# Order of the reciprocal-deviation steps on GpSimd for groups 1 to 15, in the interleaved attention and FFN schedule

A Trainium2 kernel in raw Bass, reviewed for correctness before it was run.

## The reference

~~~python
import numpy as np
import jax
import jax.numpy as jnp
def _softmax(x, axis=-1):
    return jax.nn.softmax(x, axis=axis)
def _gelu(x):
    return jax.nn.gelu(x, approximate=True)
def _silu(x):
    return jax.nn.silu(x)
def _sigmoid(x):
    return jax.nn.sigmoid(x)
def _layernorm(x, axis=-1, eps=1e-05):
    m = jnp.mean(x, axis=axis, keepdims=True)
    v = jnp.var(x, axis=axis, keepdims=True)
    return (x - m) / jnp.sqrt(v + eps)
def _scatter_add(tgt, idx, src, axis=0):
    return tgt.at[idx].add(src)
def _segment_sum(src, seg, n):
    return jax.ops.segment_sum(src, seg, n)
kernel_name = 'mk_flamingo_gated_d1_seqx_r4_f0c29f'
def setup_inputs(seed: int=0):
    np.random.seed(seed)
    _w = jnp.asarray
    def _rec_inputs():
        import jax
        import jax.numpy as jnp
        _rk = jax.random.key(seed)
        x = 7.22e-05 + 1 * jax.random.normal(jax.random.fold_in(_rk, 1), (64, 128, 512), jnp.float32)
        _lenS = 128 - jax.random.randint(jax.random.fold_in(_rk, 7), (64,), 0, max(1, 128 // 4) + 1, jnp.int32)
        _lenS2 = 128 - jax.random.randint(jax.random.fold_in(_rk, 8), (64,), 0, max(1, 128 // 4) + 1, jnp.int32)
        _ctx_2048P = jax.random.normal(jax.random.fold_in(_rk, 11), (64, 16, 512), jnp.float32)
        _ctx_2048c = jax.random.dirichlet(jax.random.fold_in(_rk, 511), 0.3 * jnp.ones((16,), jnp.float32), (64, 128))
        _ctx_2048t = jnp.einsum('bsk,bkd->bsd', _ctx_2048c, _ctx_2048P)
        _ctx_2048t = _ctx_2048t * jax.lax.rsqrt(jnp.mean(jnp.square(_ctx_2048t)) + 1e-12) * 0.953939
        ctx_2048 = 4.13588e-05 + 0.999923 * (_ctx_2048t + 0.3 * jax.random.normal(jax.random.fold_in(_rk, 611), (64, 128, 512), jnp.float32))
        _g = jax.random.normal(jax.random.fold_in(_rk, 9001), (2, 1), jnp.float32)
        _g = jnp.sign(_g) * jnp.maximum(jnp.abs(_g), 1.0) + (_g == 0) * 1.0
        g_xattn = _g[0]
        g_ffn = _g[1]
        return (x, ctx_2048, g_xattn, g_ffn)
    x, ctx_2048, g_xattn, g_ffn = _rec_inputs()
    def _L0_xattn_setup():
        import jax, jax.numpy as jnp
        import numpy as np
        B, S, DIM, HD = (4, 256, 512, 128)
        H = DIM // HD
        GN_EPS = 0.001
        def _decay_masks(n_heads, seq_len):
            gam = 1.0 - 2.0 ** (-5.0 - jnp.arange(n_heads, dtype=jnp.float32))
            idx = jnp.arange(seq_len, dtype=jnp.float32)
            expo = idx[None, :] - idx[:, None]
            D = jnp.where(expo[None, :, :] <= 0, gam[:, None, None] ** expo[None, :, :], 0.0)
            return D / jnp.sqrt(D.sum(axis=-1))[:, None, :]
        key = jax.random.key(seed)
        ks = jax.random.split(key, 8)
        x = jax.random.normal(ks[0], (B, S, DIM), dtype=jnp.float32)
        k = jax.random.normal(ks[1], (B, S, DIM), dtype=jnp.float32)
        v = jax.random.normal(ks[2], (B, S, DIM), dtype=jnp.float32)
        Wh = jax.random.normal(ks[3], (H, HD, HD), dtype=jnp.float32) / np.sqrt(HD)
        wg_w = jax.random.normal(ks[4], (DIM, DIM), dtype=jnp.float32) / np.sqrt(DIM)
        wo_w = jax.random.normal(ks[5], (DIM, DIM), dtype=jnp.float32) / np.sqrt(DIM)
        gn_gamma = jnp.ones((DIM,), dtype=jnp.float32)
        gn_beta = jnp.zeros((DIM,), dtype=jnp.float32)
        return {'x': x, 'k': k, 'v': v, 'Wh': Wh, 'wg_w': wg_w, 'wo_w': wo_w, 'gn_gamma': gn_gamma, 'gn_beta': gn_beta}
    _L0_xattn_all = _L0_xattn_setup()
    _L0_xattn_in = {k: v for k, v in _L0_xattn_all.items() if k in ('Wh', 'wg_w', 'wo_w', 'gn_gamma', 'gn_beta')}
    del _L0_xattn_all
    def _L0_ffn_setup():
        import jax, jax.numpy as jnp
        import numpy as np
        HIDDEN = 512
        INTER = 1408
        B, S = (2, 512)
        def _ternary(key, shape):
            return jax.random.randint(key, shape, -1, 2).astype(jnp.float32)
        key = jax.random.key(seed)
        ks = jax.random.split(key, 7)
        x = jax.random.normal(ks[0], (B, S, HIDDEN), dtype=jnp.float32)
        gate_w = _ternary(ks[1], (INTER, HIDDEN))
        up_w = _ternary(ks[2], (INTER, HIDDEN))
        down_w = _ternary(ks[3], (HIDDEN, INTER))
        gate_s = jax.random.uniform(ks[4], (INTER,), minval=0.01, maxval=0.1, dtype=jnp.float32)
        up_s = jax.random.uniform(ks[5], (INTER,), minval=0.01, maxval=0.1, dtype=jnp.float32)
        down_s = jax.random.uniform(ks[6], (HIDDEN,), minval=0.01, maxval=0.1, dtype=jnp.float32)
        return {'x': x, 'gate_w': gate_w, 'up_w': up_w, 'down_w': down_w, 'gate_s': gate_s, 'up_s': up_s, 'down_s': down_s}
    _L0_ffn_all = _L0_ffn_setup()
    _L0_ffn_in = {k: v for k, v in _L0_ffn_all.items() if k in ('gate_w', 'up_w', 'down_w', 'gate_s', 'up_s', 'down_s')}
    del _L0_ffn_all
    return {'x': x, 'ctx_2048': ctx_2048, 'g_xattn': g_xattn, 'g_ffn': g_ffn, 'L0_xattn_Wh': _L0_xattn_in['Wh'], 'L0_xattn_wg_w': _L0_xattn_in['wg_w'], 'L0_xattn_wo_w': _L0_xattn_in['wo_w'], 'L0_xattn_gn_gamma': _L0_xattn_in['gn_gamma'], 'L0_xattn_gn_beta': _L0_xattn_in['gn_beta'], 'L0_ffn_gate_w': _L0_ffn_in['gate_w'], 'L0_ffn_up_w': _L0_ffn_in['up_w'], 'L0_ffn_down_w': _L0_ffn_in['down_w'], 'L0_ffn_gate_s': _L0_ffn_in['gate_s'], 'L0_ffn_up_s': _L0_ffn_in['up_s'], 'L0_ffn_down_s': _L0_ffn_in['down_s']}
def reference(x, ctx_2048, g_xattn, g_ffn, L0_xattn_Wh, L0_xattn_wg_w, L0_xattn_wo_w, L0_xattn_gn_gamma, L0_xattn_gn_beta, L0_ffn_gate_w, L0_ffn_up_w, L0_ffn_down_w, L0_ffn_gate_s, L0_ffn_up_s, L0_ffn_down_s):
    import jax
    import jax.numpy as jnp
    def _L0_xattn_ref(x, k, v, Wh, wg_w, wo_w, gn_gamma, gn_beta):
        import jax, jax.numpy as jnp
        import numpy as np
        B, S, DIM, HD = (4, 256, 512, 128)
        H = DIM // HD
        GN_EPS = 0.001
        def _decay_masks(n_heads, seq_len):
            gam = 1.0 - 2.0 ** (-5.0 - jnp.arange(n_heads, dtype=jnp.float32))
            idx = jnp.arange(seq_len, dtype=jnp.float32)
            expo = idx[None, :] - idx[:, None]
            D = jnp.where(expo[None, :, :] <= 0, gam[:, None, None] ** expo[None, :, :], 0.0)
            return D / jnp.sqrt(D.sum(axis=-1))[:, None, :]
        b, s, dim = x.shape
        h, hd, _ = Wh.shape
        xh = x.reshape(b, s, h, hd)
        kh = k.reshape(b, s, h, hd)
        vh = v.reshape(b, s, h, hd)
        Q = jnp.einsum('bshd,hde->bshe', xh, Wh)
        K = jnp.einsum('bshd,hde->bshe', kh, Wh)
        V = jnp.einsum('bshd,hde->bshe', vh, Wh)
        scores = jnp.einsum('bshe,bthe->bhst', Q, K) / jnp.sqrt(jnp.float32(hd))
        Dn = _decay_masks(h, s)
        masked = scores * Dn[None, :, :, :]
        A = jnp.maximum(jnp.abs(masked.sum(axis=0)), 1.0)
        O = jnp.einsum('hst,bthe->bshe', A, V).reshape(b, s, dim)
        mu = O.mean(axis=-1, keepdims=True)
        var = O.var(axis=-1, keepdims=True)
        Y = (O - mu) / jnp.sqrt(var + GN_EPS) * gn_gamma + gn_beta
        W = jax.nn.relu(x @ wg_w)
        return W * Y @ wo_w
    def _L0_ffn_ref(x, gate_w, up_w, down_w, gate_s, up_s, down_s):
        import jax, jax.numpy as jnp
        import numpy as np
        HIDDEN = 512
        INTER = 1408
        B, S = (2, 512)
        def _ternary(key, shape):
            return jax.random.randint(key, shape, -1, 2).astype(jnp.float32)
        b, s, h = x.shape
        xf = x.reshape(b * s, h)
        g = jnp.einsum('th,ih->ti', xf, gate_w) * gate_s
        u = jnp.einsum('th,ih->ti', xf, up_w) * up_s
        hdn = jax.nn.silu(g) * u
        out = jnp.einsum('ti,hi->th', hdn, down_w) * down_s
        return out.reshape(b, s, -1)
    x = x + jnp.tanh(g_xattn[0]) * _L0_xattn_ref(_layernorm(x, axis=-1), ctx_2048, ctx_2048, L0_xattn_Wh, L0_xattn_wg_w, L0_xattn_wo_w, L0_xattn_gn_gamma, L0_xattn_gn_beta)
    x = x + jnp.tanh(g_ffn[0]) * _L0_ffn_ref(_layernorm(x, axis=-1), L0_ffn_gate_w, L0_ffn_up_w, L0_ffn_down_w, L0_ffn_gate_s, L0_ffn_up_s, L0_ffn_down_s)
    return x
_drawn_inputs = setup_inputs
def setup_inputs(seed=0):
    import zlib
    import numpy as np
    out = dict(_drawn_inputs(seed))
    spreads = {'L0_xattn_gn_gamma': (1.0, 0.2), 'L0_xattn_gn_beta': (0.0, 0.1)}
    factors = {}
    for name, (base, spread) in spreads.items():
        noise = np.random.default_rng([zlib.crc32(name.encode()), seed]).standard_normal(out[name].shape)
        drawn = base * np.exp(spread * noise) if base else spread * noise
        out[name] = jnp.asarray(drawn.astype(out[name].dtype))
    for name, factor in factors.items():
        out[name] = (out[name] * factor).astype(out[name].dtype)
    return out
~~~

## The kernel before

This version deadlocked:

~~~text
DeadlockException: Deadlock detected!
simulate(): machine quiescent with 51 timeline(s) still parked — deadlock:
  core 0 I-10976: parked on DeviceAcquire { device: Engine { engine: PE, component: WAIT_STAGE }, role: OTHER, parts: DeviceParts { mask: 65535, mode: 0 } }
  core 0 I-10976: parked on SemWait { wait: SyncWait { sync_type: semaphore, id: 227, ant_name: Some("s_h"), wait_mode: sem_ge_imm, wait_value: Some(5), wait_reg: None }, receive_overhead_ns: 29 }
  core 0 I-10977: parked on DeviceAcquire { device: Engine { engine: PE, component: WAIT_STAGE }, role: OTHER, parts: DeviceParts { mask: 65535, mode: 0 } }
  core 0 I-10978: parked on DeviceAcquire { device: Engine { engine: PE, component: WAIT_STAGE }, role: OTHER, parts: DeviceParts { mask: 65535, mode: 0 } }
  core 0 I-10979: parked on DeviceAcquire { device: Engine { engine: PE, component: WAIT_STAGE }, role: OTHER, parts: DeviceParts { mask: 65535, mode: 0 } }
  core 0 I-10980: parked on DeviceAcquire { device: Engine { engine: PE, component: WAIT_STAGE }, role: OTHER, parts: DeviceParts { mask: 65535, mode: 0 } }
  core 0 I-10981: parked on DeviceAcquire { device: Engine { engine: PE, component: WAIT_STAGE }, role: OTHER, parts: DeviceParts { mask: 65535, mode: 0 } }
  core 0 I-10982: parked on DeviceAcquire { device: Engine { engine: PE, component: WAIT_STAGE }, role: OTHER, parts: DeviceParts { mask: 65535, mode: 0 } }
[cut]
~~~

Parts that the change does not touch are left out, as marked.

~~~python
import numpy as np
import concourse.bass as bass
from concourse import mybir
from contextlib import ExitStack
B, S, D, H, HD, NI = 64, 128, 512, 4, 128, 11
INTER = NI * 128
NG = B // 4
LATE = B - 4
SEMAPHORES = (
    ["xf", "eye", "whr", "whr2", "wgr", "cols", "rows", "dec", "wor", "wor3", "dld", "outb", "lowld", "vld"]
    + [f"{name}{i}" for name in ("xl", "xa", "out") for i in range(4)]
    + [f"{name}{i}" for name in ("ct", "vst", "wst", "wl", "wys", "wyl", "x2s", "x2l") for i in range(2)]
    + [f"scr{c}" for c in range(12)] + [f"wld{c}" for c in range(8)]
    + ["ones", "eps", "rs", "rs2", "cthi", "ctlo"]
    + ["G", "tbx", "tbw", "tb2", "z", "v", "w", "lows", "o", "wo", "gm", "um", "dn"]
    + ["tbxh", "tbwh", "tb2h", "Ghi", "whhi", "cthf", "zhi", "wghi", "vev", "wev", "vhi", "wohi", "tg", "si", "hhi"]
    + ["st", "mv", "xn", "tbxe", "tbwe", "tb2e", "Glo", "whlo", "ctlf", "zlo", "wglo", "acc", "and", "low", "lowm"]
    + ["ad", "ahi", "alo", "flag", "vlo", "wolo", "y1", "y2", "wy", "wyb", "x2b", "x1", "st2", "mv2", "xn2", "ds", "h", "hlo"]
    + ["oe", "of"])
class Program:
    def __init__(self, engine, s):
        self.engine, self.s, self.seen = engine, s, {}
# ... lines 23 to 34 left out
def gated_layer(nc, x, ctx_t, wh, wh_t, wg, wo, gate_t, up_t, down_t, cols, rows, decay, eye, out):
    f32, f32r, u32, i32 = mybir.dt.float32, mybir.dt.float32r, mybir.dt.uint32, mybir.dt.int32
    ALU = mybir.AluOpType
    ACT = mybir.ActivationFunctionType
    AX = mybir.AxisListType
    stack = ExitStack()
    with stack:
        def sb(name, shape, dt=f32):
            return stack.enter_context(nc.sbuf_tensor(name, shape, dt))
# ... lines 44 to 101 left out
        ps = [stack.enter_context(nc.psum_tensor(f"ps{i}", [128, 4, 2, 128], f32)) for i in range(2)]
        banks = [p[:, 2 * i:2 * i + 2, :, :].rearrange("p a b n -> p (a b n)") for p in ps for i in range(2)]
        po = stack.enter_context(nc.psum_tensor("po", [128, 2, 2, 256], f32))
        ptb = stack.enter_context(nc.psum_tensor("ptb", [128, 4, 128], f32))
        pyb = stack.enter_context(nc.psum_tensor("pyb", [128, 512], f32))
        pz = [po[:, i, :, :].rearrange("p a n -> p (a n)") for i in range(2)]
        v_s = nc.dram_tensor("v_scratch", [128, B, D], f32, kind="Internal").ap()
        w_s = nc.dram_tensor("w_scratch", [128, B, D], f32, kind="Internal").ap()
        gate_s = nc.dram_tensor("gate_scratch", [D, INTER], f32, kind="Internal").ap()
        up_s = nc.dram_tensor("up_scratch", [D, INTER], f32, kind="Internal").ap()
        down_s = nc.dram_tensor("down_scratch", [INTER, D], f32, kind="Internal").ap()
        wy_s = [nc.dram_tensor(f"wy_scratch{i}", [2, 128, D], f32, kind="Internal").ap() for i in range(2)]
        x2_s = [nc.dram_tensor(f"x2_scratch{i}", [2, 128, D], f32, kind="Internal").ap() for i in range(2)]
# ... lines 115 to 148 left out
        s = {name: stack.enter_context(nc.semaphore(f"s_{name}")) for name in SEMAPHORES}
# ... lines 150 to 691 left out
                if not more:
                    v_acc(4 * g + 2)
                    v_lo(0)
                    v_acc(4 * g + 3)
                    break
                xt_lo(n + 1)
                norm(n + 2)
                if n + 3 < B:
                    stats(n + 3)
                v_acc(4 * g + 2)
                xt_lo(n + 2)
                norm(n + 3)
                if 2 <= g < 14:
                    low_bits(g - 2, 0)
                if n + 4 < B:
                    stats(n + 4)
                v_acc(4 * g + 3)
                xt_lo(n + 3)
                if n + 4 < B:
                    norm(n + 4)
                if n + 5 < B:
                    stats(n + 5)
                if 2 <= g < 14:
                    low_bits(g - 2, 1)
                if g == NG - 2:
                    p.wait_ge("low", 24)
                    e.tensor_reduce(lowm[:, :], low[:, :], AX.X, ALU.max).then_inc(s["lowm"])
            p.wait_ge("acc", B)
            p.wait_ge("dec", 16)
            p.wait_ge("xn", B)
            e.tensor_tensor(xr[:, 7, :].rearrange("p (h n) -> p h n", h=4), acc,
                            xr[:, 3, :].rearrange("p (h n) -> p h n", h=4), ALU.mult).then_inc(s["ad"])
            p.wait_ge("ad", 1)
            e.scalar_tensor_tensor(xr[:, 7, :], xr[:, 7, :], -1.0, xr[:, 7, :], ALU.mult, ALU.max).then_inc(s["ad"])
            p.wait_ge("ad", 2)
            e.tensor_scalar(a_sb[0][:, :], xr[:, 7, :], 1.0, None, ALU.max).then_inc(s["ahi"])
            p.wait_ge("ahi", 1)
            e.scalar_tensor_tensor(a_sb[1][:, :], xr[:, 7, :], 1.0, f(a_sb[0][:, :]), ALU.max,
                                   ALU.subtract).then_inc(s["alo"])
            p.wait_ge("lows", 1)
            e.tensor_copy(flag[:, :], ptb[0:1, 0, 0:1]).then_inc(s["flag"])
            wo_lo(0)
            wo_lo(1)
            v_lo(1)
            y_stats(0)
            y_stats(1)
            y_scaled(0)
            y_second(0)
            y_scaled(1)
            wo_lo(2)
            wo_lo(3)
            y_second(1)
            wy_lo(0)
            y_stats(2)
            y_stats(3)
            y_scaled(2)
            wy_lo(1)
            y_second(2)
            x1(0)
            y_scaled(3)
            wy_lo(2)
            y_second(3)
            stats2(0)
            x1(1)
            wy_lo(3)
            norm2(0)
            stats2(1)
            x1(2)
            norm2(1)
            stats2(2)
            x2_lo(0)
            x1(3)
            norm2(2)
            stats2(3)
            x2_lo(1)
            norm2(3)
            v_lo(2)
            x2_lo(2)
            x2_lo(3)
            p.wait_ge("rows", 16)
            p.wait_ge("tg", 1)
            e.tensor_scalar(ds, ds, tg[:, 1:2], None, ALU.mult).then_inc(s["ds"])
            for g in range(NG):
                nxt = g + 1 < NG
                a, q = 4 * (g + 1), 2 * (g + 1)
                for step in range(15):
                    if nxt and step == 0 and g == 0:
                        y_stats(a)
                        y_scaled(a)
                        y_stats(a + 1)
                        y_scaled(a + 1)
                        v_lo(q + 1)
                    if step == 0 and g:
                        finish(4 * g - 1)
                    if 1 <= step <= 11:
                        hidden(g, step - 1)
                        hidden_lo(11 * g + step - 1)
                    if step >= 12:
                        finish(4 * g + step - 12)
                    if nxt:
                        if step in (0, 1, 4, 5):
                            t = a + {0: 0, 1: 1, 4: 2, 5: 3}[step]
                            y_second(t)
                            wy_blocks(t)
                        if step in (2, 3):
                            y_stats(a + step)
                            y_scaled(a + step)
                        if step == 6:
                            wy_pair_lo(q)
                        if step in (7, 9):
                            t = a + step - 7
                            x1(t)
                            stats2(t)
                            x1(t + 1)
                            stats2(t + 1)
                        if step == 8:
                            wy_pair_lo(q + 1)
                        if step in (8, 10):
                            t = a + step - 8
                            norm2(t)
                            norm2(t + 1)
                            x2_blocks(t)
                            x2_blocks(t + 1)
                        if step == 11:
                            x2_pair_lo(q)
                        if step == 13:
                            x2_pair_lo(q + 1)
                    if g + 2 < NG:
                        if step == 11:
                            v_lo(q + 2)
                        if step in (13, 14):
                            y_stats(a + 4 + step - 13)
                            y_scaled(a + 4 + step - 13)
                        if step == 14:
                            v_lo(q + 3)
            finish(B - 1)
        @block.gpsimd
        def _(e):
            p = Program(e, s)
            powers = [0]
            def power(dst, var, eps, name):
                e.tensor_scalar(dst, var, eps, None, ALU.add).then_inc(s["eps"])
                powers[0] += 1
                p.wait_ge("eps", powers[0])
                e.tensor_tensor(dst, dst, nhalf[:, :], ALU.pow).then_inc(s[name])
            def rstd(t):
                p.wait_ge("mv", t + 1)
                power(rs[:, t % 8:t % 8 + 1], mv[:, t % 8, 1:2], 1e-5, "rs")
            def y_rstd(t):
                p.wait_ge("mv", B + t + 1)
                power(rs[:, t % 8:t % 8 + 1], mv[:, t % 8, 1:2], 1e-3, "rs")
            def rstd2(t):
                p.wait_ge("mv2", t + 1)
                power(rs2[:, t % 8:t % 8 + 1], mv2[:, t % 8, 1:2], 1e-5, "rs2")
            def ct_split(g, h):
                p.wait_ge(f"ct{h // 2}", 16 * (g + 1))
                if g >= 2:
                    p.wait_ge("v", 4 * g - 4)
                hi, lo = ct[g % 2][0][:, h, :], ct[g % 2][1][:, h, :]
                e.tensor_copy(hi, raw[:, h, :]).then_inc(s["cthi"])
                p.wait_ge("cthi", ctl(g, h))
                e.tensor_tensor(lo, raw[:, h, :], f(hi), ALU.subtract).then_inc(s["ctlo"])
            e.memset(ones[:, :], 1.0).then_inc(s["ones"])
            e.memset(nhalf[:, :], -0.5).then_inc(s["ones"])
            p.wait_ge("ones", 2)
            rstd(0)
            rstd(1)
            rstd(2)
            rstd(3)
            ct_split(0, 2)
            ct_split(0, 3)
            rstd(4)
            for g in range(NG - 1):
                n = 4 * g + 4
                if g == 0:
                    rstd(5)
                ct_split(g + 1, 0)
                if n + 2 < B:
                    rstd(n + 2)
                if n + 3 < B:
                    rstd(n + 3)
                ct_split(g + 1, 1)
                if n + 4 < B:
                    rstd(n + 4)
                ct_split(g + 1, 2)
                if n + 5 < B:
                    rstd(n + 5)
                ct_split(g + 1, 3)
            y_rstd(0)
            y_rstd(1)
            y_rstd(2)
            y_rstd(3)
            rstd2(0)
            rstd2(1)
            rstd2(2)
            rstd2(3)
            for g in range(1, NG):
                a = 4 * g
                y_rstd(a)
                y_rstd(a + 1)
                rstd2(a)
                rstd2(a + 1)
                y_rstd(a + 2)
                y_rstd(a + 3)
                rstd2(a + 2)
                rstd2(a + 3)
        @block.tensor
        def _(e):
            p = Program(e, s)
            def three(dst, lhs, rhs, k, n):
                for i, (a, b) in enumerate(((0, 0), (0, 1), (1, 0))):
                    last = e.matmul(dst, lhs[a], rhs[b], start=(k == 0 and i == 0), stop=(k == n - 1 and i == 2))
                return last
            def four(bank, src):
                for k in range(4):
                    last = e.transpose(bank[:, k, :], src[:, 128 * k:128 * k + 128], ident[:, :])
                return last
            def xt(t):
                p.wait_ge("xn", t + 1)
                p.wait_ge("eye", 16)
                if t >= 4:
                    p.wait_ge("tbxe", 1 if t == 4 else t)
                four(bank_x(t), xn[:, t % 2, :]).then_inc(s["tbx"])
            def z(n):
                g, h = divmod(n, 4)
                p.wait_ge("tbxe", 4 * g + 4)
                p.wait_ge("Glo", 1)
                if n >= 2:
                    p.wait_ge("zlo", n - 1)
                three(pz[h % 2], [q[:, h, :] for q in gs_], [q[:, h, :] for q in xnt[g % 2]], 0, 1).then_inc(s["z"])
            def v(t, half):
                g, b = divmod(t, 4)
                p.wait_ge("zlo", 4 * g + 2 * half + 2)
                p.wait_ge("ctlo", ctl(g, 3))
                if g == 0:
                    p.wait_ge("ctlf", 2)
                p.wait_ge("whlo", 1)
                if t >= 2:
                    p.wait_ge("vev", t - 1)
                    p.wait_ge("acc", t - 1)
                for h in (2 * half, 2 * half + 1):
                    for n, (i, q) in enumerate(((0, 0), (1, 0), (0, 1))):
                        last = e.matmul(ps[t % 2][:, h, :, :], ct[g % 2][i][:, h, 128 * b:128 * b + 128],
                                        wh_and_z(q, h, b), start=(n == 0), stop=(n == 2))
                if half:
                    last.then_inc(s["v"])
            def w(t):
                p.wait_ge("tbxe", t + 1)
                if t:
                    p.wait_ge("wglo", 4)
                    p.wait_ge("wev", t - (1 if t >= LATE else 0))
                if t >= LATE:
                    p.wait_ge("acc", B)
                    p.wait_ge("vev", B)
                for k in range(4):
                    if t == 0:
                        p.wait_ge("wglo", k + 1)
                    last = three(pw(t), [q[:, k, 128 * (t % 4):128 * (t % 4) + 128] for q in xnt[t // 4 % 2]],
                                 [q[:, k, :] for q in wgs], k, 4)
                last.then_inc(s["w"])
            def o(q):
                p.wait_ge("vlo", q + 1)
                p.wait_ge("alo", 1)
                if q:
                    p.wait_ge("y1", 2 * q)
                for h in range(4):
                    last = three(po[:, h // 2, :, 128 * (h % 2):128 * (h % 2) + 128], [a[:, h, :] for a in a_parts],
                                 [b[:, :, 128 * h:128 * h + 128] for b in vs_of(q)], 0, 1)
                last.then_inc(s["o"])
            def wy_t(t):
                p.wait_ge("wy", t + 1)
                if t == 0:
                    p.wait_ge("tbxe", B)
                if t == 1:
                    p.wait_ge("vev", B)
                    p.wait_ge("acc", B)
                if t in (2, 3):
                    p.wait_ge("tbwe", t - 1)
                four(bank_y(t), raw[:, 2 + t % 2, :]).then_inc(s["tbw"])
            def x2_t(t):
                p.wait_ge("xn2", t + 1)
                if t < 2:
                    p.wait_ge("tbwe", t + 3)
                else:
                    p.wait_ge("tb2e", t - 1)
                four(bank_y(t), xn[:, t % 2, :]).then_inc(s["tb2"])
            def wo_mm(t, ks):
                if 0 in ks:
                    p.wait_ge("tbwe", t + 1 if t < 4 else t // 2 + 3)
                    p.wait_ge("wolo", 4)
                    p.wait_ge(*{0: ("wev", LATE), 1: ("vev", B), 4: ("x1", 3), 5: ("tb2e", 4)}.get(t, ("x1", t - 1)))
                for k in ks:
                    last = three(py(t), [q[:, k, :] for q in wyt_of(t)], [q[k] for q in wos], k, 4)
                if 3 in ks:
                    last.then_inc(s["wo"])
            def product(exact, dst, lhs, rhs, k, n, left):
                act, wt = (rhs, lhs) if left else (lhs, rhs)
                pairs = [(wt, act[0]), (wt, act[1])] if exact else [(f(wt), f(act[0])), (wt, act[1])]
                for i, (a, b) in enumerate(pairs):
                    l, r = (a, b) if left else (b, a)
                    last = e.matmul(dst, l, r, start=(k == 0 and i == 0), stop=(k == n - 1 and i == 1))
                return last
            def up_mm(exact, g, j):
                n = 15 * g + j
                if j == 0:
                    p.wait_ge("tb2e", 2 * g + 4)
                    if g == 0:
                        for c in range(8):
                            p.wait_ge(f"wld{c}", 16)
                        p.wait_ge("wev", B)
                        p.wait_ge("acc", B)
                        p.wait_ge("flag", 1)
                if n >= 2:
                    slot_free(p, n - 2)
                for which, (wt, name) in enumerate(((gate, "gm"), (up, "um"))):
                    for k in range(4):
                        last = product(exact, banks[2 * (n % 2) + which], wt[:, k, 128 * j:128 * j + 128],
                                       [x2t[0][:, k, :], x2t[1][:, k, :]], k, 4, True)
                    last.then_inc(s[name])
            def down_mm(exact, g, t):
                n = 15 * g + 11 + t
                sl = slice(128 * t, 128 * t + 128)
                slot_free(p, n - 2)
                p.wait_ge("hlo", 11 * g + 10)
                if g == 0:
                    p.wait_ge("dld", 16)
                for i in range(NI):
                    if i == NI - 1:
                        p.wait_ge("hlo", 11 * g + 11)
                    last = product(exact, banks[2 * (n % 2)], [hid[0][:, i, sl], hid[1][:, i, sl]], down[:, i, :], i, NI, False)
                last.then_inc(s["dn"])
            def attention(g, step):
                a, q = 4 * g, 2 * g
                if step == (2 if g == 1 else 1):
                    o(q + 1)
                if step in (7, 9):
                    wo_mm(a + step - 7, range(4))
                    wo_mm(a + step - 6, range(4))
                if step == 13 and g + 1 < NG:
                    o(q + 2)
            def ffn(exact):
                for g in range(NG):
                    for step in range(15):
                        if g + 1 < NG:
                            attention(g + 1, step)
                        if step < 11:
                            up_mm(exact, g, step)
                        else:
                            down_mm(exact, g, step - 11)
            xt(0)
            p.wait_ge("whr", 16)
            wt = xr[:, 6, :].rearrange("p (h n) -> p h n", h=4)
            for h in range(4):
                last = e.matmul(pz[0][:, 128 * h:128 * h + 128], wt[:, h, :], wt[:, h, :], start=True, stop=True)
            last.then_inc(s["G"])
            xt(1)
            xt(2)
            xt(3)
            for g in range(NG):
                n, more = 4 * g + 4, g + 1 < NG
                z(4 * g)
                z(4 * g + 1)
                if g:
                    w(4 * g - (1 if more else 2))
                    z(4 * g + 2)
                    z(4 * g + 3)
                else:
                    z(2)
                    z(3)
                    w(0)
                if more:
                    xt(n)
                v(4 * g, 0)
                v(4 * g + 1, 0)
                v(4 * g, 1)
                v(4 * g + 1, 1)
                if not more:
                    v(4 * g + 2, 0)
                    v(4 * g + 2, 1)
                    v(4 * g + 3, 0)
                    v(4 * g + 3, 1)
                    w(LATE - 1)
                    break
                xt(n + 1)
                if g < NG - 2:
                    w(4 * g + (0 if g else 1))
                v(4 * g + 2, 0)
                v(4 * g + 2, 1)
                xt(n + 2)
                if g:
                    w(4 * g + (1 if g < NG - 2 else 0))
                v(4 * g + 3, 0)
                v(4 * g + 3, 1)
                xt(n + 3)
                w(4 * g + (2 if g < NG - 2 else 1))
            p.wait_ge("lowm", 1)
            p.wait_ge("ones", 1)
            p.wait_ge("tbxe", B)
            e.matmul(ptb[0:1, 0, 0:1], lowm[:, :], ones[:, :], start=True, stop=True).then_inc(s["lows"])
            w(LATE)
            o(0)
            w(LATE + 1)
            w(LATE + 2)
            wy_t(0)
# ... lines 1096 to 1128 left out
def kernel(x, ctx_2048, g_xattn, g_ffn, L0_xattn_Wh, L0_xattn_wg_w, L0_xattn_wo_w, L0_xattn_gn_gamma, L0_xattn_gn_beta,
# ... lines 1130 to 1158 left out
    args = [nc.dram_tensor(n, a.shape, _mybir.dt.from_np(a.dtype), kind="ExternalInput").ap() for n, a in arrays.items()]
    args.append(nc.dram_tensor("out", (B, S, D), _mybir.dt.float32, kind="ExternalOutput").ap())
# ... lines 1161 to 1164 left out
~~~

## The change

For each later group of four batch rows, GpSimd turns variances into reciprocal deviations, once for the retention group norm (`y_rstd`) and once for the pre-FFN layer norm (`rstd2`). The new order computes all four `y_rstd` values of a group before any of its four `rstd2` values. This is meant to follow the Vector engine's schedule, which needs all four attention normalisations in steps 0 to 5 and reaches the second layer norm only from step 7. It should remove the deadlock of the version before.

~~~diff
--- before.py
+++ after.py
@@ -888,12 +888,12 @@
             for g in range(1, NG):
                 a = 4 * g
                 y_rstd(a)
                 y_rstd(a + 1)
+                y_rstd(a + 2)
+                y_rstd(a + 3)
                 rstd2(a)
                 rstd2(a + 1)
-                y_rstd(a + 2)
-                y_rstd(a + 3)
                 rstd2(a + 2)
                 rstd2(a + 3)
         @block.tensor
         def _(e):
~~~

## The check

The check is the build for the chip, then a run in the instruction-level simulator with its race detector on. The run must end, and the outputs must be finite and agree with the reference within bounds. The ways it can end:

A. it passes
B. a data race: two accesses to the same memory (SBUF, PSUM or DRAM) that nothing orders, a PSUM bank conflict among them
C. a semaphore race: a wait that different increments can meet, or an increment or clear that is not ordered with a wait and can change what the wait sees
D. deadlock or hang: instructions wait on each other for ever, whether the build finds the cycle, the simulator stops, or the run times out
E. NaN or inf turns up in an output or on the way
F. wrong values: finite, but they differ from the reference by more than the check allows
G. a read of memory that was never written or still holds another tile's data, or an access out of bounds
H. the build refuses the kernel: no space, an operand or instruction that the hardware rules do not allow, or a check of the builder such as low-precision accumulation
I. the chip stops the program with an error

## The review, before the run

**The old cycle, and whether it is gone (highest risk).** Take loop g=0 on Vector, so a=4. `y_stats(6)` and `y_scaled(6)` run at step 2, `y_second(6)` at step 4, and `stats2(4)` and `stats2(5)` only at step 7.

The old GpSimd order put `rstd2(4)`, which waits `mv2` ≥ 5, ahead of `y_rstd(6)`. Vector's normalisation of row 6 therefore waited on GpSimd, and GpSimd waited on Vector's step 7. PE parked on `s_h` ≥ 5 fits Vector stopping in these early steps.

In the new order `y_rstd(6)` and `y_rstd(7)` wait only `mv` ≥ 71 and 72, which `y_stats` supplies at steps 2 and 3. `rstd2(4)` and `rstd2(5)` then meet step 7, before `norm2` at step 8. `rstd2(6)` and `rstd2(7)` meet step 9, before `norm2` at step 10.

**Next trip.** `y_stats(8)` comes at step 13 of g=0. By then GpSimd needs only `mv2` ≥ 8, given at step 9, so `y_rstd(8)` is reachable whether `y_scaled(8)` or `y_second(8)` consumes it. For g=13, `g + 2 < NG` still holds and rows 60 and 61 are prepared. g=14 handles 62 and 63. Each semaphore gets as many increments as before.

**PE against Vector past the old stop.**
- `o(3)` at step 2 needs `y1` ≥ 6 and `vlo` ≥ 4. Both come from Vector's step 0 through `y_scaled(5)` and `v_lo(3)`.
- `wo_mm(4)` at step 7 needs `tbwe` ≥ 5. Four `wy_lo` calls plus `wy_pair_lo(2)` at step 6 supply it.
- `wo_mm(6)` at step 9 needs `tbwe` ≥ 6 (step 8) and `x1` ≥ 5 (step 7).
- `o(4)` at step 13 needs `vlo` ≥ 5 (`v_lo(4)`, step 11) and `y1` ≥ 8 (step 3).
- `up_mm(1, 0)` needs `tb2e` ≥ 6. Four `x2_lo` calls and two pair calls, at steps 11 and 13, supply it.
- For g≥1, `o(q+1)` at step 1 needs the two `y_scaled` calls of the preceding steps 13 and 14.

No visible cycle remains.

**Slots.** `rs` and `mv` use t % 8. `y_rstd(t)` waits for `y_stats(t)`, which stands on Vector well after row t−8 was consumed, so running `y_rstd` earlier relative to `rstd2` cannot overwrite a live column. `rs2` and `mv2` are separate buffers with the same spacing. B=64 is a multiple of 8, so the column mapping carries over from the first phase.

**Semaphore order.** The visible GpSimd code increments `rs` in increasing t and `rs2` in increasing t, and the change keeps both orders. `eps` is counted by `powers[0]` at emission. Each add is therefore followed by a wait for its own count before `ALU.pow`, whatever the call order.

**PSUM.** The skill page "PSUM — Partial Sum Buffer" says that two engines on the same bank and quadrant at once raise an error. The `po` banks are guarded by `y1`. In the interleaved groups `wo_mm` is guarded by `x1` or `tb2e`, and FFN banks by `slot_free`, whose body is not shown. The first FFN use also waits `tb2e`, `wev`, `acc` and `flag`. The change touches no PSUM access.

**Numerics, shapes, initialisation.** Operands and formulas are identical: `var + eps`, then power −0.5, with 1e-3 for the group norm and 1e-5 for the layer norms. Only the order of independent operations moves. `nhalf` is covered by `p.wait_ge("ones", 2)`.

**Least trusted place.** The Scalar engine's program, the DMA-issuing queues and the bodies of `wy_pair_lo` and `x2_pair_lo` are not shown. The interleaved schedule beyond step 5 of g=0 was never reached by the deadlocked run. If one of those queues still follows an older order, another deadlock or a scratch-buffer race could surface there.

Chances: A 64%, B 9%, C 2%, D 15%, E 1%, F 6%, G 1%, H 1%, I 1%.

Forecast: A

## The result

The version passed the check. It also gave the right result on a Trainium2 chip.

## Why

The run before deadlocked and this one passed. The only difference is that `y_rstd(a + 2)` and `y_rstd(a + 3)` now stand before `rstd2(a)`, so that order decides the case.

**The cycle in the version before.** Take Vector's trip g=0, where a=4. In code order Vector has:
- `y_stats(6)` and `y_scaled(6)` at step 2, and `y_stats(7)` at step 3;
- `y_second(6)` at step 4 and `y_second(7)` at step 5;
- `stats2(4)` at step 7.

GpSimd had `y_rstd(4)`, `y_rstd(5)`, `rstd2(4)`, `rstd2(5)`, and only then `y_rstd(6)`. `rstd2(4)` waits with `p.wait_ge("mv2", t + 1)` for 5, which by its name `stats2(4)` supplies, at step 7. The row 6 deviation that Vector needs earlier came after it on GpSimd. So GpSimd waited for Vector's step 7, and Vector, three steps short of it, waited for GpSimd.

The log fits. PE was parked on `s_h` ≥ 5. If each `hidden` counts once, the fifth count is `hidden(0, 4)` at step 5. The first call on row 6 after `hidden(0, 3)` is `y_second(6)` at step 4. On that count Vector stopped at `y_second(6)`, or at `wy_blocks(6)` right behind it, and not at `y_scaled(6)`. A stop at step 2 would have left `h` lower.

**The new order.** `y_rstd(6)` and `y_rstd(7)` wait for `mv` ≥ 71 and 72, which the two `y_stats` calls at steps 2 and 3 give. `rstd2(4)` and `rstd2(5)` meet step 7, ahead of `norm2` at step 8. `rstd2(6)` and `rstd2(7)` meet step 9, ahead of `norm2` at step 10. The next group's `y_stats(8)` stands at step 13, so `y_rstd(8)` behind `rstd2(7)` blocks nothing. The first group already used this order: four `y_rstd`, then four `rstd2`.

**Small slips (not run).**
- Moving only `y_rstd(a + 2)` would leave `y_rstd(7)` behind `rstd2(4)`. Row 7's use at step 5 still precedes step 7, so the same cycle would close one step later.
- Putting the next group's `y_rstd(8)` ahead of `rstd2(6)` would make GpSimd wait for step 13, while `norm2(6)` at step 10 waits for GpSimd.

**Counts.** `rs` still rises in t and `rs2` still rises in t, each with as many increments as before. Swapping two rows within one of them could let a wait pass on the wrong row. `powers[0] += 1` numbers each `eps` wait at emission, so mixing the two kinds in another order stays consistent.

**Columns.** `rs` and `mv` turn over at t % 8. `y_rstd(t)` waits for `y_stats(t)`, which on Vector follows the use of row t−8. `rs2` and `mv2` go by names of their own; their allocation is among the omitted lines.

**Numerics.** Operands, the two constants 1e-3 and 1e-5 and the exponent −0.5 are unchanged.

**Not settled.** The bodies of `y_second`, `stats2` and `slot_free` are among the omitted lines. Which instruction Vector stood on is inferred from the names and the `s_h` value, since the log is cut.

## On a chip

A simulator run produces one set of engine timings, with the race detector looking for accesses that nothing orders, while on a chip GpSimd, Vector and PE can drift differently; here the chip run also gave the right result. For the changed part this rests on the code: each step waits on `mv`, `mv2` or `eps`, and a pure wait cycle such as the old one does not depend on timing.

## The review in hindsight

The forecast was right. The deciding step was placing both engines' calls in order: "The old GpSimd order put `rstd2(4)`, which waits `mv2` ≥ 5, ahead of `y_rstd(6)`", set against Vector's steps 2, 4 and 7. The review then carried the same test past the old stop, to `rstd2` against `norm2` at steps 8 and 10 and to `y_rstd(8)` against step 13. A second cycle between these two engines could have shown there.

One point could have been sharper. It wrote only that PE on `s_h` ≥ 5 "fits Vector stopping in these early steps". Counting `hidden` calls puts the stop after `hidden(0, 3)`, so most likely at `y_second(6)` in step 4, and makes it likely that `y_second` is the consumer. The review left that open with "whether `y_scaled(8)` or `y_second(8)` consumes it". The forecast did not depend on it.

## What to carry to other kernels

When one engine serves two chains of another engine, write both programs in order and check each wait: the instruction that supplies it must not stand behind something that itself waits for an instruction the server reaches only after this wait. After reordering to break a cycle, repeat the test for the following steps and the next trip, because moving a call too far ahead can close a cycle the other way. The semaphore value in a deadlock message, counted against the increments in code order, narrows down the step where the other engine stopped.
